# A change to a kernel

A Trainium2 kernel in raw Bass for eight cores. Each change is traced through the code before it is run; then its result is given, and at the end why.

## The inputs

From the reference program:

~~~python
kernel_name = 'mk_seq_postln_d1_jaxref_1024_1b75bf'
~~~

The reference program's inputs, by name, type and shape, before any split over the cores:

~~~text
L0_attn_x: float32 [8, 2048, 1024]
L0_attn_wq_w: float32 [1024, 1024]
L0_attn_wq_b: float32 [1024]
L0_attn_wk_w: float32 [1024, 1024]
L0_attn_wk_b: float32 [1024]
L0_attn_wv_w: float32 [1024, 1024]
L0_attn_wv_b: float32 [1024]
L0_attn_wo_w: float32 [1024, 1024]
L0_attn_wo_b: float32 [1024]
L0_ffn_wqkv: float32 [2, 1024, 1536]
L0_ffn_q_scale: float32 [2, 64]
L0_ffn_k_scale: float32 [2, 64]
L0_ffn_wo: float32 [2, 512, 1024]
L0_ffn_ln_g: float32 [2, 1024]
L0_ffn_ln_b: float32 [2, 1024]
L0_ffn_w1: float32 [2, 1024, 5460]
L0_ffn_b1: float32 [2, 5460]
L0_ffn_w2: float32 [2, 2730, 1024]
L0_ffn_b2: float32 [2, 1024]
~~~

## The kernel

This version passes the check below. Parts that the changes do not touch are left out, as marked.

~~~python
import contextlib
import collections
import itertools
import numpy as np
import ml_dtypes
import concourse.bass as bass
import concourse.mybir as mybir
from concourse.bass_utils import run_bass_kernel_spmd
F32 = mybir.dt.float32
BF16 = mybir.dt.bfloat16
AF = mybir.ActivationFunctionType
ALU = mybir.AluOpType
AX = mybir.AxisListType
BF = ml_dtypes.bfloat16
D = 1024
T = 2048
NT = T // 128
NF = D // 128
NP = 8
HD = 64
GSCALE = HD ** -0.5
LP = 4
WIN = 512
NW = T // WIN
HID = 2730
HIDP = 2816
NHC = HIDP // 128
QK_SCALE = 8.0
GOFF = 60.0
LOFF = 36.0
MASKED = -30000.0
SHUF_SWAP = [i ^ 1 for i in range(32)]
def _pair_perm():
    pp = np.empty(HD, np.int64)
    pp[0::2] = np.arange(32)
    pp[1::2] = np.arange(32) + 32
    return pp
def host_constants():
# ... lines 39 to 48 left out
    c["g_cos"] = np.tile(cos64, (2, 1)).astype(np.float32)
    c["g_sin"] = np.tile(sin64, (2, 1)).astype(np.float32)
# ... lines 51 to 57 left out
    def inter(even, odd):
        out = np.empty((64, T))
        out[0::2] = even; out[1::2] = odd
        return np.tile(out, (2, 1)).astype(np.float32)
# ... lines 62 to 70 left out
    ones2 = np.zeros((128, 128), np.float32)
# ... lines 72 to 75 left out
def prep_weights(inp):
# ... lines 77 to 79 left out
    def rows(a, k):
        m = a.shape[1]
        return np.ascontiguousarray(a.reshape(k, 128, m).transpose(1, 0, 2).reshape(128, k * m))
    def spread(v):
        return np.ascontiguousarray(np.broadcast_to(np.asarray(v).reshape(1, -1), (128, np.asarray(v).size)))
    wq = np.asarray(inp["L0_attn_wq_w"])[:, gperm]
    wk = np.asarray(inp["L0_attn_wk_w"])[:, gperm]
    wv = np.asarray(inp["L0_attn_wv_w"])
# ... lines 88 to 98 left out
    for l in range(2):
# ... lines 100 to 103 left out
        qs = np.tile(np.asarray(inp["L0_ffn_q_scale"][l])[perm], 2)
        ks = np.tile(np.asarray(inp["L0_ffn_k_scale"][l])[perm], 2)
# ... lines 106 to 118 left out
        w2p[:HID] = np.asarray(inp["L0_ffn_w2"][l])
        w[f"l{l}_w2"] = rows(w2p, NHC)
        w[f"l{l}_b2"] = spread(inp["L0_ffn_b2"][l])
    return w
class Step:
    def __init__(self):
        self.tr = self.qk = self.nk = self.mlp = self.w2 = None
        self.av, self.segs, self.done, self.ex = [], [], [], []
MM = {"V": 8, "K": 8, "Q": 8, "s": 1, "W": 8, "X": 8, "v": 8, "k": 8, "q": 8, "o": 4, "h": 8, "Y": 8}
PAIR_JOBS = [("K", 0), ("K", 1), ("s", 4), ("K", 2), ("s", 5), ("K", 3), ("s", 6), ("Q", 0), ("s", 7), ("Q", 1), ("s", 0),
             ("Q", 2), ("s", 1), ("Q", 3), ("s", 2), ("s", 3)]
LAYER_TILES = [[(4, 0, 0, 512)], [(5, 128, 0, 384), (7, 384, 384, 128)], [(6, 256, 0, 256), (1, 0, 256, 256)],
               [(3, 0, 0, 512)], [(2, 0, 0, 384), (0, 0, 384, 128)]]
def layer_units(w):
    if w > 0:
        return LAYER_TILES
    return [LAYER_TILES[0], LAYER_TILES[1], LAYER_TILES[2][:1]]
class Plan:
    def __init__(self):
        self.steps, self.jobs, self.units, self.chunks = [], [], [], []
        self.queue, self.open, self.pend = [], None, []
        self.later = collections.defaultdict(list)
        self.ended, self.banks = {}, []
        self.wide, self.turn = False, 0
        self.norms = []
        self.lns = []
        self.load()
        self.attention()
        self.layer(0)
        self.layer(1)
        self.index = {j: g for g, j in enumerate(self.jobs)}
    def bank(self, job):
        if self.wide:
            self.turn = (self.turn + 1) % 4
            return 4 + self.turn
        return 13 - max(6, self.banks[-1]) if self.banks else 6
    def now(self):
        return len(self.steps)
    def push(self, kind, l, a, b, ready=0):
        self.queue.append((ready, (kind, l, a, b)))
        self.queue.sort(key=lambda j: "ho".find(j[1][0]) % 3)
    def step(self, mm=0, qk=None, tr=None, mlp=None, w2=None, nk=None):
        s = Step()
        now = self.now()
        s.tr, s.qk, s.mlp, s.w2, s.nk = tr, qk, mlp, w2, nk
        while mm > 0:
            if self.open is None:
                i = next((i for i, (ready, _) in enumerate(self.queue) if ready <= now), None)
                if i is None or (len(s.done) > 1 and not self.wide):
                    break
                job = self.queue.pop(i)[1]
                self.open = [len(self.jobs), 0, MM[job[0]]]
                self.jobs.append(job)
                self.banks.append(self.bank(job))
            g, m0, end = self.open
            m1 = end if self.jobs[g][0] == "h" else min(end, m0 + mm)
            s.segs.append((g, m0, m1))
            mm -= 2 if self.jobs[g][0] == "h" else m1 - m0
            if m1 == end:
                s.done.append(g)
                self.open = None
            else:
                self.open[1] = m1
        if qk is not None:
            self.pend.append(qk)
        first = qk is not None and self.pend and self.units[self.pend[0]][2] and self.units[self.pend[0]][0] > 0
        while len(self.pend) > (3 if first else 2) or (qk is None and nk is None and self.pend and not s.av):
            s.av.append(self.pend.pop(0))
            first = False
        s.ex = self.later.pop(now, [])
        if self.lns and self.lns[0][0] <= now:
            _, l, t = self.lns[0]
            if t < 2 or ("h", l, t - 2, 0) in self.ended:
                self.lns.pop(0)
                s.ex.append(("L2", l + 1, t))
                self.push("h", l, t, 0, now + (3 if t < 12 else 2))
        self.steps.append(s)
        for g in s.done:
            self.ended[self.jobs[g]] = now
            self.follow(self.jobs[g], now)
        for u in s.av:
            if self.units[u][-1]:
                self.closed(self.units[u][0], now)
        return s
    def mm_left(self):
        return sum(2 if j[0] == "h" else MM[j[0]] for _, j in self.queue) + (self.open[2] - self.open[1] if self.open else 0)
    def follow(self, job, now):
        kind, l, a, b = job
        if kind == "s" and b == 3:
            self.later[now + 1].append(("G1", 0, a))
            self.later[now + 3].append(("G2", 0, a))
        elif kind == "W" and b == 1:
            self.later[now + 1].append(("L1", 0, a))
            self.later[now + 3].append(("L2", 0, a))
            self.push("X", 0, a, 0, now + 6)
        elif kind == "o" and b == 1:
            self.later[now + (4 if a < 12 else 3)].append(("L1", l + 1, a))
            self.lns.append((now + (6 if a < 12 else 5), l, a))
        elif kind in "kq":
            self.later[now + 1].append(("SQ", l, job))
            if kind == "q":
                self.norms.append((now + 2, l, a, b))
    def closed(self, n, now):
        kind, l, a, b = self.chunks[n]
        if kind == "g" and a == NP - 1:
            for t in range(4 * b, 4 * b + 4):
                for h in range(2):
                    self.push("W", 0, t, h, now + (8 if b < 3 else 4))
        elif kind == "l" and b == LP - 1 and a < NW - 1:
            for i in range(4):
                for h in range(2):
                    self.push("o", l, 4 * a + i, h, now + 3 + 4 * i)
    def load(self):
        for i in range(NT + 1):
# ... lines 233 to 242 left out
            while self.queue:
                self.step(8)
        for t in range(4):
            self.push("V", 0, t, 1)
            if t < 2:
                self.push("s", 0, 0, 7 - 4 * t)
        while self.queue:
            self.step(8)
    def attention(self):
        for p in range(NP):
            if p < 4:
                for t in range(4 * p + 4, min(4 * p + 8, NT)):
                    self.push("V", 0, t, 1)
            if p < NP - 1:
                for kind, c in PAIR_JOBS:
                    self.push(kind, 0, p + 1, c)
            total = self.mm_left()
            given = 0
            for j in range(4):
                n = len(self.chunks)
                self.chunks.append(("g", 0, p, j))
                for kt in range(NT):
                    u = len(self.units)
                    self.units.append((n, kt, kt == 0, kt == NT - 1))
                    s = 16 * j + kt
                    if p < NP - 1:
                        want = min(total, -(-total * (s + 1) // 56))
                        self.step(want - given, qk=u)
                        given = want
                    else:
                        self.step(5, qk=u)
            assert p == NP - 1 or self.mm_left() == 0, (p, self.mm_left())
        while self.pend:
            self.step(8)
    def window_jobs(self, l, w):
        for c in range(LP):
            self.push("k", l, w, c)
            self.push("q", l, w, c)
            if c > 0 and c < 3:
                self.push("v", l, w, 2 * c - 2)
                self.push("v", l, w, 2 * c - 1)
    def norm(self, mm):
        if self.norms and self.norms[0][0] <= self.now():
            _, l, w, c = self.norms.pop(0)
            u = len(self.units)
            self.units.append((None, (l, w, c), False, False))
            self.later[self.now() + 1].append(("F", l, (w, c)))
            self.ended[("n", l, w, c)] = self.now()
            self.step(mm, nk=u)
# ... lines 292 to 348 left out
    def unit_ready(self, l, w, c):
        need = ("n", l, w, c)
        if self.wide and self.open is not None or ("v", l, w, 3) not in self.ended:
            return False
        return need in self.ended and self.ended[need] + 2 < self.now()
class Sems:
    def __init__(self, nc, es):
        self.nc, self.es = nc, es
    def add(self, *names):
        for n in names:
            self.__setattr__(n, self.es.enter_context(self.nc.semaphore(n)))
class Mem:
    pass
class Count:
    def __init__(self):
        self.n = 0
    def up(self):
        self.n += 1
        return 1
def build_nc():
    nc = bass.Bass("TRN2", target_bir_lowering=False)
    X = nc.dram_tensor("x", [T, D], F32, kind="ExternalInput").ap()
    OUT = nc.dram_tensor("out", [T, D], F32, kind="ExternalOutput").ap()
    dins = {}
    def din(name, shape, dt=F32):
        dins[name] = nc.dram_tensor(name, list(shape), dt, kind="ExternalInput").ap()
# ... lines 375 to 387 left out
    spill_x2 = nc.dram_tensor("spill_x2", [T, D], F32, kind="Internal").ap()
    spill_x3 = nc.dram_tensor("spill_x3", [T, D], F32, kind="Internal").ap()
    spill_x1 = [nc.dram_tensor(f"spill_x1{l}", [T + 1, D], F32, kind="Internal").ap() for l in range(2)]
    plan = Plan()
    JOBS, INDEX, UNITS, CHUNKS, STEPS = plan.jobs, plan.index, plan.units, plan.chunks, plan.steps
    before, last, evicted, nv, ns = [], {}, [], 0, 0
    for g, job in enumerate(JOBS):
        before.append(last.get(plan.banks[g]))
        last[plan.banks[g]] = g
        if job[0] in "hY":
# ... lines 398 to 403 left out
    NU = len(UNITS)
# ... lines 405 to 413 left out
    NM = len(mlp_order[0])
    def mlp_pair(i):
        if i < 9:
            return i % 3, i - 3 if i >= 3 else None
        p = (i - 9) % 4
        if i - 9 >= 4:
            return p, i - 4
        return p, 6 + p if p < 3 else None
# ... lines 422 to 424 left out
    with es:
        KB = 1024
        base = 3
        arena = es.enter_context(nc.sbuf_tensor("ARENA", [128, (207 - base) * KB // 4], F32)).ap()
        s = Sems(nc, es)
        m = Mem()
        def at(kb, elems, dt, p0=0, pn=128):
            size = 4 if dt == F32 else 2
            e0 = int((kb - base) * KB) // size
            return arena.bitcast(dt)[p0:p0 + pn, e0:e0 + elems]
        def small(name, cols, dt=F32):
            return es.enter_context(nc.sbuf_tensor(name, [128, cols], dt)).ap()
        ident = small("ident_s", 128, BF16)
        tri = small("tri_s", 512, BF16)
        ones2 = small("ones2_s", 128, BF16)
        bqk = small("bqk_s", 4 * NP)
# ... lines 441 to 453 left out
        PS = es.enter_context(nc.psum_tensor("PS", [128, 4096], F32)).ap()
        PSB = PS.bitcast(BF16)
        def bank(b, n=1):
            return PS[:, b * 512:(b + n) * 512]
        def bank16(b):
            return PSB[:, b * 1024:(b + 1) * 1024]
# ... lines 460 to 463 left out
        m.XIN = [at(83 + 4 * i, D, F32) for i in range(4)]
# ... lines 465 to 467 left out
        m.WV = [at(131 + 8 * i, NF * 512, BF16) for i in range(2)]
        m.WO = at(131, NF * D, BF16)
        m.COS, m.SIN = at(147, T, F32), at(155, T, F32)
        m.XR = [at(147 + 4 * i, D, F32) for i in range(4)]
        m.WQK = [at(163 + 4 * i, NF * 256, BF16) for i in range(2)]
        m.XB = [at(163 + 2 * i, D, BF16) for i in range(2)]
        m.BO = at(167, D, F32)
        m.TA = [at(171 + 4 * i, 512, F32) for i in range(2)]
        m.TB = [at(173 + 4 * i, 512, F32) for i in range(2)]
        m.SQ = [at(179 + i, 512, BF16) for i in range(2)]
        m.P = [at(181 + 2 * i, D, BF16) for i in range(3)]
        m.RAB = [at(187 + 4 * i, 1024, F32) for i in range(2)]
        m.RA = [at(187 + 4 * i, 512, F32) for i in range(2)]
        m.RB = [at(189 + 4 * i, 512, F32) for i in range(2)]
        m.R = [at(195 + 2 * i, 512, F32) for i in range(2)]
        m.BV = at(199, D, F32)
        m.LQK = at(35, NF * D, BF16)
        m.LV = at(51, NF * 512, BF16)
        m.LO = at(59, 4 * D, BF16)
# ... lines 487 to 517 left out
        D_x = [s.D_x0, s.D_x1, s.D_x2, s.D_x3]
# ... lines 519 to 529 left out
        def exps(u):
            kind, l, a, b = CHUNKS[UNITS[u][0]]
            if valued[u] % 4 < 3:
                return m.P[valued[u] % 4]
            return P4[2 if kind == "l" else int(a >= 4)]
        def job_done(e, *job):
            e.wait_ge(s.T_pj, INDEX[job] + 1)
        def job_evicted(e, g):
            eng, n = evicted[g]
            if eng == "V":
                e.wait_ge(s.V_pj, n)
            else:
                e.wait_ge(s.S_pj, n)
        rope = {j: r for r, j in enumerate(j for j in JOBS if j[0] in "KQ")}
        rope_job = {r: j for j, r in rope.items()}
        def rope_index(p, idx):
            return rope[("Q", 0, p, idx) if idx < 4 else ("K", 0, p, idx - 4)]
        def lrope(l, w, r):
            return 32 * l + 8 * w + r
        def tab_ready(e, l, w):
            e.wait_ge(D_tab[w], 16 * ((2 * l + 1 + (w == 3)) if w % 2 else l + 1))
        def sums_used(e, n):
            if n < 32:
                e.wait_ge(s.P_ot, n + 1)
            else:
                e.wait_ge(s.V_ot, n - 31)
        def ln_index(stage, t):
            return 16 * stage + t
        def after_w2(e, l):
            e.wait_ge(s.T_w2, 16 * (l + 1))
        def sync_program(e):
            for i in range(2):
                e.dma_start(out=m.XIN[i], in_=X[i * 128:(i + 1) * 128, :]).then_inc(D_x[i], 16)
            e.dma_start(out=ident, in_=dins["ident"]).then_inc(s.D_c, 16)
            e.dma_start(out=tri, in_=dins["tri"]).then_inc(s.D_c, 16)
            e.dma_start(out=ones2, in_=dins["ones2"]).then_inc(s.D_c, 16)
            e.dma_start(out=bqk, in_=dins["bqk"]).then_inc(s.D_c, 16)
            for i in range(2, 4):
                e.dma_start(out=m.XIN[i], in_=X[i * 128:(i + 1) * 128, :]).then_inc(D_x[i], 16)
            e.dma_start(out=m.BV, in_=dins["bv"]).then_inc(s.D_bv, 16)
            for l in range(2):
                e.dma_start(out=sc[l], in_=dins[f"l{l}_sc"]).then_inc(s.D_sc, 16)
                e.dma_start(out=m.SR[l], in_=dins[f"l{l}_sr"]).then_inc(s.D_sc, 16)
            e.dma_start(out=m.COS, in_=dins["g_cos"]).then_inc(s.D_cs, 16)
            e.dma_start(out=m.SIN, in_=dins["g_sin"]).then_inc(s.D_cs, 16)
            for i in range(4, NT):
                e.wait_ge(s.V_xc, i - 3)
                e.dma_start(out=m.XIN[i % 4], in_=X[i * 128:(i + 1) * 128, :]).then_inc(D_x[i % 4], 16)
            for l in range(2):
                e.dma_start(out=spill_x1[l][0:1, 512:1024], in_=dins["zrow"]).then_inc(s.D_z, 16)
            e.wait_ge(s.T_av, 384)
            e.dma_start(out=m.TAB[0], in_=dins["xpos"][0]).then_inc(s.D_tab0, 16)
            job_done(e, "Q", 0, NP - 1, 3)
            e.dma_start(out=m.BO, in_=dins["bo"]).then_inc(s.D_bo, 16)
            e.wait_ge(s.V_rb, 64)
            for t in range(4):
                e.dma_start(out=m.XR[t], in_=X[t * 128:(t + 1) * 128, :]).then_inc(D_xr[t], 16)
            for t in range(NT):
                e.wait_ge(s.V_ln, ln_index(0, t) + 1)
                e.dma_start(out=spill_x2[t * 128:(t + 1) * 128, :], in_=m.XR[t % 4]).then_inc(D_st[t % 4], 16)
                if t + 4 < NT:
                    e.wait_ge(s.P_xb, t + 1)
                    e.wait_ge(D_st[t % 4], 16 * (t // 4 + 1))
                    e.dma_start(out=m.XR[t % 4], in_=X[(t + 4) * 128:(t + 5) * 128, :]).then_inc(D_xr[t % 4], 16)
            for l in range(2):
                sync_layer(e, l)
            for i in range(4):
                e.wait_ge(D_st[i], 16 * 12)
            for i in range(3):
                e.wait_ge(D_ms[i], 16 * (12 if i == 0 else 10))
        def sync_layer(e, l):
# ... lines 601 to 622 left out
            for w in range(NW):
# ... lines 624 to 626 left out
                for t in range(4 * w, 4 * w + 4):
                    e.wait_ge(s.V_pj, evicted[INDEX[("o", l, t, 1)]][1])
                    e.dma_start(out=spill_x1[l][t * 128 + 1:(t + 1) * 128 + 1, :], in_=m.XR[t % 4]).then_inc(D_st[t % 4], 16)
                    e.wait_ge(D_st[t % 4], 16 * (k0 + t // 4 + 1))
                    if t == 0:
                        e.wait_ge(s.D_z, 32)
# ... lines 633 to 646 left out
            for t in range(NT):
# ... lines 648 to 656 left out
                if t + 3 < NT:
# ... lines 658 to 660 left out
                    e.dma_start(out=m.XM[t % 3], in_=spill_x1[l][(t + 3) * 128 + 1:(t + 4) * 128 + 1, :]).then_inc(D_mx[t % 3], 16)
                if l == 1 and t + 4 < NT:
                    e.wait_ge(s.P_xr, 32 + t + 1)
                    e.dma_start(out=m.X2R[t % 4], in_=spill_x2[(t + 4) * 128:(t + 5) * 128, :]).then_inc(D_y[t % 4], 16)
        def gpsimd_program(e):
            own, sq, xr, xb = Count(), Count(), Count(), Count()
            e.dma_start(out=m.WV[0], in_=dins["wv"][0]).then_inc(s.D_wv0, 16)
            e.dma_start(out=m.WQK[0], in_=dins["wqk"][0]).then_inc(s.D_qk0, 16)
            e.memset(m.Vall[:, :, 64:128], 1.0).then_inc(s.P_one, 1)
            e.dma_start(out=m.WV[1], in_=dins["wv"][1]).then_inc(s.D_wv1, 16)
            e.dma_start(out=m.WQK[1], in_=dins["wqk"][1]).then_inc(s.D_qk1, 16)
            normed = {}
            added = {}
            mtile = [0, 0]
            w1_next = [4, 4]
            for now, st in enumerate(STEPS):
                if st.qk is not None:
                    n, i = UNITS[st.qk][:2]
                    kind, l, a, b = CHUNKS[n]
                    if kind == "g" and b == 0 and i == 3:
                        gpsimd_weights(e, a)
                    if kind == "g" and a == NP - 1 and b == 0 and i == 6:
                        for t in range(4):
                            e.wait_ge(s.D_bo, 16)
                            e.wait_ge(D_xr[t], 16)
                            e.tensor_tensor(m.XR[t], m.XR[t], m.BO, ALU.add).then_inc(s.P_xr, xr.up())
                    if kind == "l" and b == 0 and i == 0 and a < NW - 1:
                        gpsimd_fold(e, l, a + 1)
                for g in st.done:
                    kind, l, a, b = JOBS[g]
                    if kind in "KQ":
                        r = rope[JOBS[g]]
                        dst = (m.KT if kind == "K" else m.QT)[a % 2][:, b * 512:(b + 1) * 512]
                        e.wait_ge(s.V_ra, r + 1)
                        e.wait_ge(s.V_rb, r + 1)
                        e.tensor_tensor(dst, m.TA[r % 2], m.TB[r % 2], ALU.add).then_inc(s.P_kq, 1)
                        if r >= 2:
                            k0, _, p0, c0 = rope_job[r - 2]
                            job_done(e, "s", 0, p0, c0 + (4 if k0 == "K" else 0))
                        e.wait_ge(s.P_kq, r + 1)
                        e.tensor_tensor(m.SQ[r % 2], dst, dst, ALU.mult).then_inc(s.P_sq, sq.up())
                    elif kind in "kq":
                        r = lrope(l, a, 2 * b + (kind == "q"))
                        tab = m.TAB[a][:, (1536 if kind == "k" else 512):(2048 if kind == "k" else 1024)]
                        e.wait_ge(s.V_ta, r + 1)
                        job_evicted(e, g)
                        e.wait_ge(s.P_tab, 8 * l + 2 * (a + 1))
                        if r >= 4:
                            e.wait_ge(s.V_kq, r - 3)
                        e.tensor_tensor(m.TR[r % 4], m.TB[r % 2], tab, ALU.mult).then_inc(s.P_own, own.up())
                        e.wait_ge(s.P_own, own.n)
                        e.tensor_tensor(m.TR[r % 4], m.TA[r % 2], m.TR[r % 4], ALU.add).then_inc(s.P_ab, 1)
# ... lines 713 to 725 left out
                for n, h in normed.pop(now, []):
# ... lines 727 to 729 left out
                    if h == 0:
                        e.tensor_tensor(oa, m.RA[n % 2][0:64, :], m.R[n % 2][0:64, :], ALU.mult).then_inc(s.P_own, own.up())
                    else:
                        e.wait_ge(s.P_own, own.n)
                        e.wait_ge(s.P_sq, sq.n)
                        e.wait_ge(s.P_xr, xr.n)
                        e.wait_ge(s.P_xb, xb.n)
                        e.tensor_tensor(ob, m.RB[n % 2][64:128, :], m.R[n % 2][64:128, :], ALU.mult).then_inc(s.P_ot, 1)
                        e.wait_ge(s.P_ot, n + 1)
                for what, stage, t in st.ex:
                    if what == "L2" and stage == 0:
                        e.wait_ge(s.V_ln, ln_index(0, t) + 1)
                        if t >= 2:
                            job_done(e, "X", 0, t - 2, 0)
                        e.tensor_copy(m.XB[t % 2], m.XR[t % 4]).then_inc(s.P_xb, xb.up())
                        if t + 4 < NT:
                            added.setdefault(now + 3, []).append(t + 4)
                for t in added.pop(now, []):
                    e.wait_ge(D_xr[t % 4], 16 * (t // 4 + 1))
                    e.tensor_tensor(m.XR[t % 4], m.XR[t % 4], m.BO, ALU.add).then_inc(s.P_xr, xr.up())
                if st.mlp is not None:
                    l, cc, b = st.mlp
# ... lines 752 to 763 left out
                if st.w2 is not None:
# ... lines 765 to 773 left out
                    else:
                        e.tensor_tensor(m.XM[t % 3], m.XM[t % 3], m.B2, ALU.add).then_inc(s.P_own, own.up())
                        e.wait_ge(D_y[t % 4], 16 * (t // 4 + 1))
                        e.wait_ge(s.P_own, own.n)
# ... lines 778 to 783 left out
        def gpsimd_weights(e, p):
            if p + 2 < NP:
                job_done(e, "Q", 0, p, 3)
                e.dma_start(out=m.WQK[p % 2], in_=dins["wqk"][p + 2]).then_inc(D_qk[p % 2], 16)
            if p == 3:
                job_done(e, "V", 0, 15, 1)
                e.dma_start(out=m.WO, in_=dins["wo"]).then_inc(s.D_wo, 16)
            if p == 4:
                e.wait_ge(s.T_av, 256)
                e.dma_start(out=m.LQK, in_=dins["l0_wqk"]).then_inc(s.D_lw, 16)
                e.dma_start(out=m.LV, in_=dins["l0_wv"]).then_inc(s.D_lw, 16)
        def gpsimd_layer(e, l):
            if l == 0:
                job_done(e, "W", 0, 15, 1)
            else:
                after_w2(e, 0)
            gpsimd_fold(e, l, 0)
            e.memset(m.vall[:, :, 64:128], 1.0).then_inc(s.P_lone, 1)
        def gpsimd_fold(e, l, w):
            e.wait_ge(s.D_sc, 64)
            tab_ready(e, l, w)
            for k in (3, 1):
                tab = m.TAB[w][:, k * 512:(k + 1) * 512]
                e.tensor_scalar(tab, tab, sc[l][:, k:k + 1], None, ALU.mult).then_inc(s.P_tab, 1)
        def tensor_program(e):
            mtile = [0, 0]
            e.wait_ge(s.D_c, 64)
            for st in STEPS:
                if st.tr is not None:
                    i = st.tr
                    e.wait_ge(s.V_xc, i + 1)
                    if i >= 2:
                        e.wait_ge(s.S_xt, i - 1)
                    for c in range(NF):
                        k = e.transpose(bank16(i % 2)[:, c * 128:(c + 1) * 128], m.XC[i % 3][:, c * 128:(c + 1) * 128], ident)
                    k.then_inc(s.T_tr, 1)
                if st.qk is not None:
                    tensor_scores(e, st.qk)
                if st.nk is not None:
                    tensor_sums(e, st.nk)
                for g, m0, m1 in st.segs:
                    tensor_job(e, g, m0, m1)
                for u in st.av:
                    tensor_values(e, u)
                if st.mlp is not None:
                    l, cc, b = st.mlp
                    i = mtile[l]
                    mtile[l] += 1
                    tensor_hidden(e, l, i, cc, b)
                if st.w2 is not None:
                    tensor_output(e, *st.w2)
        def tensor_scores(e, u):
            n, i, first, final = UNITS[u]
            kind, l, a, b = CHUNKS[n]
            S = bank(2 * (u % 2), 2)
            if u >= 2:
                e.wait_ge(s.S_exp, u - 1)
            else:
                e.wait_ge(s.S_xt, NT)
            if kind == "g":
                if b == 0 and i == 0:
# ... lines 845 to 847 left out
                e.matmul(S[:, 512:1024], kt[64:128, i * 128:(i + 1) * 128], q[64:128, :],
                         start=True, stop=True).then_inc(s.T_qk, 1)
            else:
                if i == 0:
# ... lines 852 to 864 left out
        def masked(w, i):
            if i == 0 or (i == 2 and w == 0):
                return [(0, 0, 128)]
            if i in (1, 2):
                return [(0, 0, 128), (384, 0 if i == 1 else 256, 128)]
            return [(384, 256, 128)] if i == 3 else [(256, 256, 256)]
        def tensor_sums(e, u):
            l, w, c = UNITS[u][1]
            S = bank(2 * (u % 2), 2)
            r = lrope(l, w, 2 * c)
            e.wait_ge(s.S_exp, u - 1)
            if u in layer_u0 and l == 1:
                e.wait_ge(s.V_w2, 16)
            e.wait_ge(s.S_sq, r + 2)
            e.matmul(S[:, 0:512], ones2, m.SQL[r % 4], start=True, stop=True)
            e.matmul(S[:, 512:1024], ones2, m.SQL[r % 4 + 1], start=True, stop=True).then_inc(s.T_qk, 1)
        def tensor_values(e, u):
            n, i, first, final = UNITS[u]
            kind, l, a, b = CHUNKS[n]
            P = exps(u)
# ... lines 885 to 912 left out
        def tensor_job(e, g, m0, m1):
# ... lines 914 to 924 left out
            if kind == "V":
                if m0 == 0:
                    e.wait_ge(s.S_xt, a + 1)
                    e.wait_ge(D_wv[b], 16)
                for c in range(m0, m1):
                    k = e.matmul(out, m.XW[a // 4][:, c, (a % 4) * 128:(a % 4 + 1) * 128], m.WV[b][:, c * 512:(c + 1) * 512],
                                 start=c == 0, stop=c == 7)
            elif kind in "KQ":
                if m0 == 0:
                    e.wait_ge(s.S_xt, 4 * b + 4)
                    e.wait_ge(D_qk[a % 2], 16 * (a // 2 + 1))
                col = 128 if kind == "K" else 0
                for c in range(m0, m1):
                    k = e.matmul(out, m.WQK[a % 2][:, c * 256 + col:c * 256 + col + 128], m.XW[b][:, c, :],
                                 start=c == 0, stop=c == 7)
            elif kind == "s":
                r = rope_index(a, b)
                e.wait_ge(s.P_sq, r + 1)
                k = e.matmul(out, ones2, m.SQ[r % 2], start=True, stop=True)
            elif kind == "W":
                if m0 == 0:
                    e.wait_ge(s.P_ot, 28 + a // 4 + 1)
                    e.wait_ge(s.D_wo, 16)
                for c in range(m0, m1):
                    k = e.matmul(out, m.OT[c][:, a * 128:(a + 1) * 128], m.WO[:, c * D + b * 512:c * D + (b + 1) * 512],
                                 start=c == 0, stop=c == 7)
            elif kind in "XhY":
                if m0 == 0:
# ... lines 953 to 1021 left out
            k.then_inc(s.T_w2, 1)
        def vector_program(e):
            own = Count()
            guard = Count()
            mtile = [0, 0]
            sums, recips, outs = {}, {}, {}
            e.memset(tiny, 1e-30).then_inc(s.V_cst, 1)
            e.memset(eps, 1e-5).then_inc(s.V_cst, 1)
            for now, st in enumerate(STEPS):
                if st.tr is not None:
                    i = st.tr
                    e.wait_ge(D_x[i % 4], 16 * (i // 4 + 1))
                    if i >= 3:
                        e.wait_ge(s.T_tr, i - 2)
                    e.tensor_copy(m.XC[i % 3], m.XIN[i % 4]).then_inc(s.V_xc, 1)
                for n in outs.pop(now, []):
                    kind, l, a, b = CHUNKS[n]
                    if a >= 2:
                        job_done(e, "o", l, 4 * a - 5, 1)
                    e.wait_ge(s.S_rc, n - 31)
                    e.tensor_tensor(m.oT[a % 2][b][0:64, :], m.RA[n % 2][0:64, :], m.R[n % 2][0:64, :], ALU.mult)
                    e.tensor_tensor(m.oT[a % 2][b][64:128, :], m.RB[n % 2][64:128, :], m.R[n % 2][64:128, :],
                                    ALU.mult).then_inc(s.V_ot, 1)
                for u in (u for u in st.av if UNITS[u][3]):
                    n = UNITS[u][0]
                    e.wait_ge(s.T_av, valued[u] + 1)
                    if n >= 2:
                        sums_used(e, n - 2)
                    e.tensor_copy(m.RAB[n % 2], bank(4, 2)).then_inc(s.V_oe, 1)
                    if CHUNKS[n][0] == "l":
                        outs.setdefault(now + (1 if CHUNKS[n][2:] == (NW - 1, LP - 1) else 2), []).append(n)
# ... lines 1053 to 1072 left out
                for what, a, b in st.ex:
                    if what == "G1":
                        p = b
                        x = mx[p % 2]
                        e.wait_ge(s.V_pj, evicted[INDEX[("s", 0, p, 3)]][1])
                        e.reduce_max(mk, x[:, 4:8], axis=AX.X).then_inc(s.V_g, guard.up())
                        e.wait_ge(s.V_g, guard.n)
                        e.tensor_scalar(gprod, x[:, 0:4], mk, None, ALU.mult).then_inc(s.V_g, guard.up())
                        e.wait_ge(s.V_g, guard.n)
                        e.tensor_copy(gsw[0:64, :], gprod[64:128, :]).then_inc(s.V_g, guard.up())
                        e.tensor_copy(gsw[64:128, :], gprod[0:64, :]).then_inc(s.V_g, guard.up())
                        e.wait_ge(s.V_g, guard.n)
                        e.tensor_tensor(gc, gprod, gsw, ALU.max).then_inc(s.V_g, guard.up())
                    elif what == "G2":
                        e.wait_ge(s.S_gg, 2 * (b + 1))
                        e.tensor_scalar(gbias[b % 2], gc, -1.01 * GSCALE, GOFF, ALU.mult, ALU.add).then_inc(s.V_g, guard.up())
                    elif what == "F":
                        vector_final(e, a, *b)
# ... lines 1091 to 1094 left out
                if st.mlp is not None:
# ... lines 1096 to 1105 left out
                    e.scalar_tensor_tensor(m.H2[b][cc], bank(2 * mlp_pair(i)[0]), b1c[:, cc:cc + 1], m.GL[j % 3],
                                           ALU.add, ALU.mult).then_inc(s.V_h2, 1)
                if st.w2 is not None:
                    l, t = st.w2
                    e.wait_ge(s.T_w2, 16 * l + t + 1)
                    e.wait_ge(s.P_xr, 16 + 16 * l + t + 1)
                    e.tensor_tensor(m.XM[t % 3], bank(2 * (t % 3), 2), m.XM[t % 3], ALU.add).then_inc(s.V_w2, 1)
                    if l == 1:
                        e.wait_ge(s.V_w2, 16 + t + 1)
                        for h in range(2):
                            e.bn_stats(stats[t % 4][:, 6 * h:6 * h + 6], m.XM[t % 3][:, h * 512:(h + 1) * 512]).then_inc(s.V_own, own.up())
                    if l == 0 and t == NT - 1:
                        vector_layer(e, 1)
        def vector_layer(e, l):
            if l == 0:
                job_done(e, "Q", 0, NP - 1, 3)
            else:
                e.wait_ge(s.T_g, NM)
            e.memset(m.XW[0][:, 4:8, 0:1], 0.0).then_inc(s.V_x0, 1)
        def vector_bound(e, l, own):
            e.wait_ge(s.D_sc, 64)
            for k in range(2):
                e.reduce_max(lm[:, k:k + 1], m.SR[l][:, 64 * k:64 * k + 64], axis=AX.X,
                             apply_absolute_value=True).then_inc(s.V_own, own.up())
            e.wait_ge(s.V_own, own.n)
            e.tensor_tensor(lbias[l], lm[:, 0:1], lm[:, 1:2], ALU.mult).then_inc(s.V_own, own.up())
            e.wait_ge(s.V_own, own.n)
            e.tensor_scalar(lbias[l], lbias[l], -1.02 * QK_SCALE, LOFF, ALU.mult, ALU.add).then_inc(s.V_lb, 1)
        def vector_mean(e, stage, t, own):
            k = ln_index(stage, t)
            st = stats[t % 4]
            if stage in (1, 2):
                e.wait_ge(D_sh[t % 4], 16 * (4 * (stage - 1) + t // 4 + 1))
                e.bn_stats(st[:, 6:12], m.XR[t % 4][:, 512:1024]).then_inc(s.V_own, own.up())
            e.wait_ge(s.V_own, own.n)
            if k >= 4:
                e.wait_ge(s.V_ln, k - 3)
            e.bn_aggr(mv[t % 4], st).then_inc(s.V_mv, 1)
        def vector_norm(e, stage, t, own):
            k = ln_index(stage, t)
            e.wait_ge(s.S_rs, k + 1)
            if stage in (0, 3):
                z = m.XR[t % 4] if stage == 0 else m.XM[t % 3]
                e.scalar_tensor_tensor(nmr[t % 4], mv[t % 4][:, 0:1], -1.0, rstd[t % 4], ALU.mult, ALU.mult).then_inc(s.V_own, own.up())
                e.wait_ge(s.V_own, own.n)
                e.tensor_scalar(z, z, rstd[t % 4], nmr[t % 4], ALU.mult, ALU.add).then_inc(s.V_ln, 1)
                return
            l = stage - 1
            e.wait_ge(s.D_lc, 48 * (l + 1))
            e.wait_ge(s.V_ln, k)
            e.scalar_tensor_tensor(m.LNT, m.XR[t % 4], mv[t % 4][:, 0:1], m.LG, ALU.subtract, ALU.mult).then_inc(s.V_own, own.up())
            e.wait_ge(s.V_own, own.n)
            if t >= 2:
                job_done(e, "h", l, t - 2, 0)
            e.scalar_tensor_tensor(m.HB[t % 2], m.LNT, rstd[t % 4], m.LB, ALU.mult, ALU.add).then_inc(s.V_ln, 1)
        def vector_job(e, g, own):
            kind, l, a, b = JOBS[g]
# ... lines 1163 to 1167 left out
            if kind in "kq":
# ... lines 1169 to 1174 left out
                if r >= 2:
                    e.wait_ge(s.P_ab, r - 1)
                    e.wait_ge(s.S_sq, r - 1)
                e.scalar_tensor_tensor(m.TA[r % 2], src, sc[l][:, k:k + 1], tab, ALU.mult, ALU.mult).then_inc(s.V_ta, 1)
                e.stream_shuffle(m.TB[r % 2], src, SHUF_SWAP).then_inc(s.V_pj, 1)
                return
            if kind == "V":
                if a == 0 and b == 0:
                    e.wait_ge(s.D_bv, 16)
                for k in range(4):
                    p = 4 * b + k
# ... lines 1186 to 1189 left out
            elif kind in "KQ":
# ... lines 1191 to 1193 left out
                if r == 0:
                    e.wait_ge(s.D_cs, 32)
                if r >= 2:
                    e.wait_ge(s.P_kq, r - 1)
                e.scalar_tensor_tensor(m.TA[r % 2], src, bqk[:, b0:b0 + 1], m.COS[:, cols], ALU.add, ALU.mult).then_inc(s.V_ra, 1)
                e.stream_shuffle(m.TB[r % 2], src, SHUF_SWAP).then_inc(s.V_pj, 1)
                e.wait_ge(s.V_pj, evicted[g][1])
                e.scalar_tensor_tensor(m.TB[r % 2], m.TB[r % 2], bqk[:, b0 + 8:b0 + 9], m.SIN[:, cols],
                                       ALU.add, ALU.mult).then_inc(s.V_rb, 1)
            elif kind == "s":
                e.reduce_max(mx[a % 2][:, b:b + 1], src, axis=AX.X).then_inc(s.V_pj, 1)
            elif kind == "W":
# ... lines 1206 to 1208 left out
                e.wait_ge(s.V_pj, evicted[g][1])
                e.bn_stats(stats[a % 4][:, 6 * b:6 * b + 6], z).then_inc(s.V_own, own.up())
            elif kind == "X":
                w, i = divmod(a, 4)
# ... lines 1213 to 1228 left out
            elif kind == "o":
# ... lines 1230 to 1232 left out
                if b == 0:
                    e.wait_ge(s.V_pj, evicted[g][1])
                    e.bn_stats(stats[a % 4][:, 0:6], z).then_inc(s.V_own, own.up())
        def vector_final(e, l, w, c):
            e.wait_ge(s.S_ri, sums_of.index(sum_unit[(l, w, c)]) + 1)
            for i, dst in enumerate((m.kT[w % 3][c], m.qT[w % 2][c])):
                r = lrope(l, w, 2 * c + i)
                e.wait_ge(s.P_ab, r + 1)
                e.scalar_tensor_tensor(dst, m.RI[:, 512 * i:512 * i + 512], 1e12, m.TR[r % 4], ALU.min, ALU.mult).then_inc(s.V_kq, 1)
        def scalar_program(e):
            own = Count()
# ... lines 1244 to 1247 left out
            for st in STEPS:
# ... lines 1249 to 1253 left out
                if st.qk is not None:
# ... lines 1255 to 1259 left out
                    if kind == "g" and i == 3:
                        if CHUNKS[n] == ("g", 0, 0, 0):
                            e.wait_ge(s.S_xt, NT)
                        if CHUNKS[n] == ("g", 0, 4, 0):
                            e.wait_ge(s.V_pj, evicted[INDEX[("V", 0, NT - 1, 1)]][1])
                    if kind == "g":
                        if first:
# ... lines 1267 to 1281 left out
                if st.nk is not None:
# ... lines 1283 to 1288 left out
                    e.wait_ge(s.T_qk, u + 1)
                    e.activation(m.RI, bank(2 * (u % 2), 2), AF.Ln, bias=tiny).then_inc(s.S_exp, 1)
                    e.wait_ge(s.S_exp, u + 1)
                    e.activation(m.RI, m.RI, AF.Exp, scale=-0.5).then_inc(s.S_ri, 1)
# ... lines 1293 to 1302 left out
                for n in closed:
                    p = n % 2
                    e.wait_ge(s.V_oe, n + 1)
                    sums_used(e, n - 2)
                    e.activation(m.R[p][0:64, :], m.RA[p][64:128, :], AF.Ln).then_inc(s.S_own, own.up())
                    e.activation(m.R[p][64:128, :], m.RB[p][0:64, :], AF.Ln).then_inc(s.S_own, own.up())
                    e.wait_ge(s.S_own, own.n)
                    e.activation(m.R[p], m.R[p], AF.Exp, scale=-1.0).then_inc(s.S_rc, 1)
                closed = [UNITS[u][0] for u in st.av if UNITS[u][3] and CHUNKS[UNITS[u][0]][0] == "l"]
                for what, a, b in st.ex:
                    if what == "G1":
                        e.wait_ge(s.V_g, 6 * b + 5)
                        e.activation(gc, gc, AF.Ln, bias=tiny).then_inc(s.S_gg, gg.up())
                        e.wait_ge(s.S_gg, gg.n)
                        e.activation(gc, gc, AF.Exp, scale=0.5).then_inc(s.S_gg, gg.up())
                    elif what == "L1":
                        k = ln_index(a, b)
                        e.wait_ge(s.V_mv, k + 1)
                        e.activation(rstd[b % 4], mv[b % 4][:, 1:2], AF.Ln, bias=eps).then_inc(s.S_own, own.up())
                        e.wait_ge(s.S_own, own.n)
                        e.activation(rstd[b % 4], rstd[b % 4], AF.Exp, scale=-0.5).then_inc(s.S_rs, 1)
# ... lines 1324 to 1386 left out
~~~

## The check

Each version is built for the chip and then run in the instruction-level simulator with its race detector on. The run must end, and the outputs must be finite and agree with the reference within bounds. A version can fail by a data race, a semaphore race, a deadlock, NaN or inf, wrong values, a read of memory that it has not written, or a refusal by the build. The simulator fills memory that was never written with NaN and refuses most reads of bytes that still belong to an earlier tile.

## Change 1, to the kernel above

~~~diff
--- before.py
+++ after.py
@@ -125,8 +125,8 @@
         self.tr = self.qk = self.nk = self.mlp = self.w2 = None
         self.av, self.segs, self.done, self.ex = [], [], [], []
 MM = {"V": 8, "K": 8, "Q": 8, "s": 1, "W": 8, "X": 8, "v": 8, "k": 8, "q": 8, "o": 4, "h": 8, "Y": 8}
-PAIR_JOBS = [("K", 0), ("K", 1), ("s", 4), ("K", 2), ("s", 5), ("K", 3), ("s", 6), ("Q", 0), ("s", 7), ("Q", 1), ("s", 0),
-             ("Q", 2), ("s", 1), ("Q", 3), ("s", 2), ("s", 3)]
+PAIR_JOBS = [("K", 0), ("K", 1), ("K", 2), ("s", 4), ("K", 3), ("s", 5), ("Q", 0), ("s", 6), ("Q", 1), ("s", 7),
+             ("Q", 2), ("s", 0), ("Q", 3), ("s", 1), ("s", 2), ("s", 3)]
 LAYER_TILES = [[(4, 0, 0, 512)], [(5, 128, 0, 384), (7, 384, 384, 128)], [(6, 256, 0, 256), (1, 0, 256, 256)],
                [(3, 0, 0, 512)], [(2, 0, 0, 384), (0, 0, 384, 128)]]
 def layer_units(w):
@@ -139,6 +139,7 @@
         self.queue, self.open, self.pend = [], None, []
         self.later = collections.defaultdict(list)
         self.ended, self.banks = {}, []
+        self.left = {}
         self.wide, self.turn = False, 0
         self.norms = []
         self.lns = []
@@ -166,14 +167,17 @@
                 i = next((i for i, (ready, _) in enumerate(self.queue) if ready <= now), None)
                 if i is None or (len(s.done) > 1 and not self.wide):
                     break
-                job = self.queue.pop(i)[1]
+                job = self.queue[i][1]
+                if job[0] in "KQsV" and qk is not None and self.left.get(self.bank(job), -2) + 1 > now:
+                    break
+                self.queue.pop(i)
                 self.open = [len(self.jobs), 0, MM[job[0]]]
                 self.jobs.append(job)
                 self.banks.append(self.bank(job))
             g, m0, end = self.open
-            m1 = end if self.jobs[g][0] == "h" else min(end, m0 + mm)
+            m1 = end if self.jobs[g][0] in "hX" else min(end, m0 + mm)
             s.segs.append((g, m0, m1))
-            mm -= 2 if self.jobs[g][0] == "h" else m1 - m0
+            mm -= 2 if self.jobs[g][0] in "hX" else m1 - m0
             if m1 == end:
                 s.done.append(g)
                 self.open = None
@@ -195,6 +199,7 @@
         self.steps.append(s)
         for g in s.done:
             self.ended[self.jobs[g]] = now
+            self.left[self.banks[g]] = now + (2 if self.jobs[g][0] in "KQ" else 1)
             self.follow(self.jobs[g], now)
         for u in s.av:
             if self.units[u][-1]:
@@ -249,31 +254,38 @@
         while self.queue:
             self.step(8)
     def attention(self):
-        for p in range(NP):
+        for p in range(NP - 2):
             if p < 4:
                 for t in range(4 * p + 4, min(4 * p + 8, NT)):
                     self.push("V", 0, t, 1)
-            if p < NP - 1:
-                for kind, c in PAIR_JOBS:
-                    self.push(kind, 0, p + 1, c)
-            total = self.mm_left()
-            given = 0
-            for j in range(4):
+            for kind, c in PAIR_JOBS:
+                self.push(kind, 0, p + 1, c)
+            self.pairs([(p, j) for j in range(4)], 54, 3)
+        for kind, c in PAIR_JOBS:
+            self.push(kind, 0, NP - 1, c)
+        self.pairs([(6, 0), (6, 1)], 28, 4)
+        for p, j in ((7, 0), (7, 1), (6, 2), (7, 2), (6, 3), (7, 3)):
+            n = len(self.chunks)
+            self.chunks.append(("g", 0, p, j))
+            for kt in range(NT):
+                u = len(self.units)
+                self.units.append((n, kt, kt == 0, kt == NT - 1))
+                self.step(3, qk=u)
+        while self.pend:
+            self.step(8)
+    def pairs(self, chunks, steps, most):
+        total = self.mm_left()
+        given = 0
+        for s, ((p, j), kt) in enumerate(itertools.product(chunks, range(NT))):
+            if kt == 0:
                 n = len(self.chunks)
                 self.chunks.append(("g", 0, p, j))
-                for kt in range(NT):
-                    u = len(self.units)
-                    self.units.append((n, kt, kt == 0, kt == NT - 1))
-                    s = 16 * j + kt
-                    if p < NP - 1:
-                        want = min(total, -(-total * (s + 1) // 56))
-                        self.step(want - given, qk=u)
-                        given = want
-                    else:
-                        self.step(5, qk=u)
-            assert p == NP - 1 or self.mm_left() == 0, (p, self.mm_left())
-        while self.pend:
-            self.step(8)
+            u = len(self.units)
+            self.units.append((n, kt, kt == 0, kt == NT - 1))
+            want = min(total, -(-total * (s + 1) // steps))
+            self.step(min(most, want - given), qk=u)
+            given = total - self.mm_left()
+        assert self.mm_left() == 0, (chunks, self.mm_left())
     def window_jobs(self, l, w):
         for c in range(LP):
             self.push("k", l, w, c)
@@ -474,7 +486,7 @@
         m.BO = at(167, D, F32)
         m.TA = [at(171 + 4 * i, 512, F32) for i in range(2)]
         m.TB = [at(173 + 4 * i, 512, F32) for i in range(2)]
-        m.SQ = [at(179 + i, 512, BF16) for i in range(2)]
+        m.SQ = [at(k, 512, BF16) for k in (179, 180, 205, 206)]
         m.P = [at(181 + 2 * i, D, BF16) for i in range(3)]
         m.RAB = [at(187 + 4 * i, 1024, F32) for i in range(2)]
         m.RA = [at(187 + 4 * i, 512, F32) for i in range(2)]
@@ -558,23 +570,24 @@
         def after_w2(e, l):
             e.wait_ge(s.T_w2, 16 * (l + 1))
         def sync_program(e):
+            e.dma_start(out=ident, in_=dins["ident"]).then_inc(s.D_id, 16)
             for i in range(2):
                 e.dma_start(out=m.XIN[i], in_=X[i * 128:(i + 1) * 128, :]).then_inc(D_x[i], 16)
-            e.dma_start(out=ident, in_=dins["ident"]).then_inc(s.D_c, 16)
-            e.dma_start(out=tri, in_=dins["tri"]).then_inc(s.D_c, 16)
-            e.dma_start(out=ones2, in_=dins["ones2"]).then_inc(s.D_c, 16)
-            e.dma_start(out=bqk, in_=dins["bqk"]).then_inc(s.D_c, 16)
+            e.dma_start(out=m.BV, in_=dins["bv"]).then_inc(s.D_bv, 16)
             for i in range(2, 4):
                 e.dma_start(out=m.XIN[i], in_=X[i * 128:(i + 1) * 128, :]).then_inc(D_x[i], 16)
-            e.dma_start(out=m.BV, in_=dins["bv"]).then_inc(s.D_bv, 16)
+            for i in range(4, NT):
+                e.wait_ge(s.V_xc, i - 3)
+                e.dma_start(out=m.XIN[i % 4], in_=X[i * 128:(i + 1) * 128, :]).then_inc(D_x[i % 4], 16)
+                if i == 4:
+                    e.dma_start(out=ones2, in_=dins["ones2"]).then_inc(s.D_c, 16)
+                    e.dma_start(out=bqk, in_=dins["bqk"]).then_inc(s.D_c, 16)
+                    e.dma_start(out=tri, in_=dins["tri"]).then_inc(s.D_c, 16)
+                    e.dma_start(out=m.COS, in_=dins["g_cos"]).then_inc(s.D_cs, 16)
+                    e.dma_start(out=m.SIN, in_=dins["g_sin"]).then_inc(s.D_cs, 16)
             for l in range(2):
                 e.dma_start(out=sc[l], in_=dins[f"l{l}_sc"]).then_inc(s.D_sc, 16)
                 e.dma_start(out=m.SR[l], in_=dins[f"l{l}_sr"]).then_inc(s.D_sc, 16)
-            e.dma_start(out=m.COS, in_=dins["g_cos"]).then_inc(s.D_cs, 16)
-            e.dma_start(out=m.SIN, in_=dins["g_sin"]).then_inc(s.D_cs, 16)
-            for i in range(4, NT):
-                e.wait_ge(s.V_xc, i - 3)
-                e.dma_start(out=m.XIN[i % 4], in_=X[i * 128:(i + 1) * 128, :]).then_inc(D_x[i % 4], 16)
             for l in range(2):
                 e.dma_start(out=spill_x1[l][0:1, 512:1024], in_=dins["zrow"]).then_inc(s.D_z, 16)
             e.wait_ge(s.T_av, 384)
@@ -667,13 +680,17 @@
             e.dma_start(out=m.WV[0], in_=dins["wv"][0]).then_inc(s.D_wv0, 16)
             e.dma_start(out=m.WQK[0], in_=dins["wqk"][0]).then_inc(s.D_qk0, 16)
             e.memset(m.Vall[:, :, 64:128], 1.0).then_inc(s.P_one, 1)
-            e.dma_start(out=m.WV[1], in_=dins["wv"][1]).then_inc(s.D_wv1, 16)
-            e.dma_start(out=m.WQK[1], in_=dins["wqk"][1]).then_inc(s.D_qk1, 16)
             normed = {}
             added = {}
             mtile = [0, 0]
             w1_next = [4, 4]
             for now, st in enumerate(STEPS):
+                if st.tr == 8:
+                    e.wait_ge(D_x[0], 48)
+                    e.dma_start(out=m.WV[1], in_=dins["wv"][1]).then_inc(s.D_wv1, 16)
+                if st.tr == 12:
+                    e.wait_ge(D_x[0], 64)
+                    e.dma_start(out=m.WQK[1], in_=dins["wqk"][1]).then_inc(s.D_qk1, 16)
                 if st.qk is not None:
                     n, i = UNITS[st.qk][:2]
                     kind, l, a, b = CHUNKS[n]
@@ -694,11 +711,11 @@
                         e.wait_ge(s.V_ra, r + 1)
                         e.wait_ge(s.V_rb, r + 1)
                         e.tensor_tensor(dst, m.TA[r % 2], m.TB[r % 2], ALU.add).then_inc(s.P_kq, 1)
-                        if r >= 2:
-                            k0, _, p0, c0 = rope_job[r - 2]
+                        if r >= 4:
+                            k0, _, p0, c0 = rope_job[r - 4]
                             job_done(e, "s", 0, p0, c0 + (4 if k0 == "K" else 0))
                         e.wait_ge(s.P_kq, r + 1)
-                        e.tensor_tensor(m.SQ[r % 2], dst, dst, ALU.mult).then_inc(s.P_sq, sq.up())
+                        e.tensor_tensor(m.SQ[r % 4], dst, dst, ALU.mult).then_inc(s.P_sq, sq.up())
                     elif kind in "kq":
                         r = lrope(l, a, 2 * b + (kind == "q"))
                         tab = m.TAB[a][:, (1536 if kind == "k" else 512):(2048 if kind == "k" else 1024)]
@@ -807,7 +824,7 @@
                 e.tensor_scalar(tab, tab, sc[l][:, k:k + 1], None, ALU.mult).then_inc(s.P_tab, 1)
         def tensor_program(e):
             mtile = [0, 0]
-            e.wait_ge(s.D_c, 64)
+            e.wait_ge(s.D_id, 16)
             for st in STEPS:
                 if st.tr is not None:
                     i = st.tr
@@ -931,6 +948,8 @@
                                  start=c == 0, stop=c == 7)
             elif kind in "KQ":
                 if m0 == 0:
+                    if a == 0:
+                        e.wait_ge(s.D_c, 48)
                     e.wait_ge(s.S_xt, 4 * b + 4)
                     e.wait_ge(D_qk[a % 2], 16 * (a // 2 + 1))
                 col = 128 if kind == "K" else 0
@@ -940,7 +959,7 @@
             elif kind == "s":
                 r = rope_index(a, b)
                 e.wait_ge(s.P_sq, r + 1)
-                k = e.matmul(out, ones2, m.SQ[r % 2], start=True, stop=True)
+                k = e.matmul(out, ones2, m.SQ[r % 4], start=True, stop=True)
             elif kind == "W":
                 if m0 == 0:
                     e.wait_ge(s.P_ot, 28 + a // 4 + 1)
@@ -1028,8 +1047,7 @@
             e.memset(tiny, 1e-30).then_inc(s.V_cst, 1)
             e.memset(eps, 1e-5).then_inc(s.V_cst, 1)
             for now, st in enumerate(STEPS):
-                if st.tr is not None:
-                    i = st.tr
+                for i in ((0, 1, 2) if st.tr == 0 else () if st.tr is None or st.tr + 2 >= NT else (st.tr + 2,)):
                     e.wait_ge(D_x[i % 4], 16 * (i // 4 + 1))
                     if i >= 3:
                         e.wait_ge(s.T_tr, i - 2)
~~~

### Trace

1. Hunks in order.
- `PAIR_JOBS` is reordered: three K jobs come first, and `("s", 3)` stays last.
- `Plan.left` is added, with a new `break` in `step` that delays K, Q, s and V jobs by bank (6 or 7). `X` now runs whole at cost 2.
- `attention` is rewritten: pairs 0 to 5 go through `pairs(..., 54, 3)`. Pair 7's jobs run under `pairs([(6, 0), (6, 1)], 28, 4)`. Chunks of pairs 7 and 6 then alternate, beginning with `(7, 0)`.
- `m.SQ` grows from 2 to 4 slots (KB 179, 180, 205, 206), with `% 4` in gpsimd and tensor.
- `sync_program` is reordered: `ident` uses `D_id`, and `ones2`, `bqk`, `tri` use `D_c`. The `WV[1]` and `WQK[1]` loads move into the steps.
- Tensor waits for `D_id` 16, and for `D_c` 48 before pair 0's K/Q jobs. The vector cast into `m.XC` runs two steps ahead.

2. SQ slots. 512 BF16 is 1024 bytes, so slot 3 spans KB 206 to 207, exactly the arena's end. `BV` ends at 203. Any tenant of 205 to 207 would be among the omitted buffer lines, so an overlap cannot be tested here. Reuse: gpsimd's write for r waits for the `s` job of r-4. In the new order r=4 (Q0) follows s4, r=5 follows s5, r=6 follows s6 and r=7 follows s7. K0 of the next pair (r=8) needs s0 of this pair, which is earlier. `e.wait_ge(s.P_sq, r + 1)` orders the read, so these lines close.

3. Constants. Three DMAs on `D_c` give 48, and the wait is 48, a full total, so it does not rest on DMA order. `bqk` is read by vector after the K/Q product, which follows that wait on TensorE. `D_id` has one DMA and the wait is 16. The lines that name the semaphores are left out and the diff does not alter them, so whether `D_id` exists there cannot be read. Other readers of `D_c`, if any, are also unseen.

4. Moved loads and casts. `WV[1]` is waited on through `D_wv[b]` and `WQK[1]` through `D_qk[a % 2]`, each with its own semaphore. At `st.tr == 8` gpsimd waits `D_x[0]` 48, the third load of slot 0 (tile 8). At 12 it waits 64, tile 12. The sync stream issues tile 8 after `V_xc` 5, and vector casts tiles 0, 1, 2 at step 0 and then `tr+2`. The cast of tile i waits `T_tr` i-2, that is, transpose i-3, issued one step earlier. No cycle appears in those lines.

5. KT and QT. Pair 7 writes `KT[1]` and `QT[1]` while pair 6 runs. Pair 5's score matmuls precede the pair 7 K jobs on TensorE. The Trainium skill states that MATMULs complete in program order, and `T_pj` then carries the order to vector and gpsimd. Pairs 6 and 7 use opposite parities, so both can be live during the alternation.

6. The new stall. A finished K or Q at step n sets `left = n + 2`, so its bank reopens at n+3. An s job reopens it at n+2. `bank` alternates 6 and 7 outside wide mode, and the short circuit on `"KQsV"` avoids moving `turn`. Call the banks A and B. In pair 7's queue K0 is A, K1 B, K2 A, s4 B, K3 A, s5 B, and so on: every later K or Q falls on A.

7. Does pair 0 fit in its 64 steps? Total is 4 V jobs (32) plus 72 = 104, wanted over 54 steps, at most 3 a step. About 29 steps bring it through K2. Each further A job has a period near 5, so Q3 ends near 54 and s3 near 57. Then G1 is near 58 and G2 near 60, before the next pair at 64. Pairs 3 to 5 carry only 72 and are lighter. These close.

8. Pair 7 in 32 steps, step numbers counted from chunk `(6, 0)`. The cumulative want is `-(-72 * (s + 1) // 28)`: 3, 6, 8, 11, 13, 16, 18, 21, 24, 26, ...
- K0 ends at 2, K1 at 5, K2 at 8 (24 done). A reopens at 11.
- Step 9: s4 on B (25 done), then K3 hits the `break`. Step 10 stalls too.
- Steps 11 and 12: K3 at 4 each, done at 12 (33). A reopens at 15. Step 13: s5.
- The period of 4 repeats: Q0 ends at 16, Q1 at 20, Q2 at 24, Q3 at 28 (69 done), with s6 at 17, s7 at 21, s0 at 25.
- Step 29: s1 on B (70). s2 needs A, which opens at 31. Step 30 stalls.
- Step 31: mm = min(4, 2) = 2. s2 on A gives 71. `len(s.done) > 1` is false with one entry, and s3 on B (open at 31) gives 72.
The assertion `self.mm_left() == 0` holds with no step to spare.

9. Where do G1 and G2 fall for pair 7? `follow` puts `("G1", 0, a)` at `now + 1` and `("G2", 0, a)` at `now + 3`: steps 32 and 34. Step 32 is already the first unit of chunk `(7, 0)`, since the loop over `(7, 0), (7, 1), (6, 2), ...` starts immediately. The old schedule had pair 6's full 64 steps, with want met at 56, so G2 preceded the first exponential of pair 7.

10. Can the scalar engine get through step 32? Its program handles `if st.qk is not None:` before the `for what, a, b in st.ex:` loop. So the exponential of unit `(7, 0), kt=0` is issued before G1's `e.activation(gc, gc, AF.Ln, bias=tiny).then_inc(s.S_gg, ...)`. That exponential needs pair 7's `gbias[1]`, which vector writes only in G2 after `e.wait_ge(s.S_gg, 2 * (b + 1))`, that is, 16. The count reaches 16 only by pair 7's two scalar activations, which stand behind the exponential in the same strict-FIFO engine stream.

11. Is the exponential's wait certain? The lines after `if first:` are left out. `gbias` is written on VectorE and is the per-pair bias; the Trainium skill states that engines are ordered only through semaphores, so the first unit of a pair needs such a wait, and `V_g` is the only counter G2 raises (6 a pair: five in G1, one in G2). With pair 7 that is 48, while vector can reach only 47 before `S_gg` 16. Scalar waits for vector's G2, G2 waits for scalar's G1, and G1 sits after the waiting exponential: a cycle. Were there no wait, the stale read of `gbias[1]` would be a fault of another kind, not a pass.

12. Do later interleavings add more? `sums_used` and `RAB[n % 2]` go by chunk number n, and `R[n % 2]` likewise, so order (7,0), (7,1), (6,2) does not change their parity. `closed` for pair 7, window 0 can push `W` while pair 6 window 0 is already finished; each later window b has (6, b) ahead of (7, b). No earlier failure is shown.

13. Weighing. The SQ slots, constants and load moves close on printed waits, apart from omitted declarations such as `D_id`. The certain fault is the schedule: the bank stall pushes s3 to step 31, so pair 7's first exponential precedes the G1 that produces its bias. The forecast is that the scalar, vector and then tensor engines stop at that point for ever.

Verdict before the run: it deadlocks (chance of passing: 8 in 100).

### Result

The version deadlocked.

~~~text
DeadlockException: Deadlock detected!
simulate(): machine quiescent with 5 timeline(s) still parked — deadlock:
  Core 0: DVE waits for ACT, ACT waits for DVE.
  Core 0: DVE is stuck at I-16982 (EventSemaphore, just before kernel.py:1106): S_gg (Sem164) is 14 and must be >= 16. ACT I-20935 (Activation, kernel.py:1333) would add 1, but comes 4 instructions after I-20931, where ACT is stuck; 1 more instruction would add to it.
  Core 0: ACT is stuck at I-20931 (EventSemaphore, just before kernel.py:1287): V_g (Sem180) is 47 and must be >= 48. DVE I-16983 (TensorScalarPtr, kernel.py:1106) would add 1, but comes 1 instruction after I-16982, where DVE is stuck.
  Core 0: SP is stuck at I-96 (EventSemaphore, just before kernel.py:602): V_ln (Sem182) is 0 and must be >= 1. DVE I-17029 (TensorScalarPtr, kernel.py:1169) would add 1, but comes 47 instructions after I-16982, where DVE is stuck; 63 more instructions would add to it.
  Core 0: PL is stuck at I-1214 (EventSemaphore, just before kernel.py:748): V_rc (Sem177) is 100 and must be >= 104. DVE I-16985 (Reciprocal, kernel.py:1090) would add 1, but comes 3 instructions after I-16982, where DVE is stuck; 27 more instructions would add to it.
  Core 0: PE is stuck at I-6134 (EventSemaphore, just before kernel.py:864): S_exp (Sem158) is 416 and must be >= 417. ACT I-20933 (Activation, kernel.py:1287) would add 1, but comes 2 instructions after I-20931, where ACT is stuck; 271 more instructions would add to it.
~~~

## Trying a fix

Steps 9 to 11 found it: ACT needs `V_g` 48 (at 47), DVE needs `S_gg` 16 (at 14). Chunk `(7, 0)` must follow G2, so `(6, 2)` moves ahead. The new order also breaks two TensorE orders: W's fixed `P_ot` count, and X queued behind the next W batch.

~~~diff
--- before.py
+++ after.py
@@ -158,5 +158,5 @@
     def push(self, kind, l, a, b, ready=0):
         self.queue.append((ready, (kind, l, a, b)))
-        self.queue.sort(key=lambda j: "ho".find(j[1][0]) % 3)
+        self.queue.sort(key=lambda j: "hoX".find(j[1][0]) % 4)
     def step(self, mm=0, qk=None, tr=None, mlp=None, w2=None, nk=None):
         s = Step()
@@ -265,5 +265,5 @@
             self.push(kind, 0, NP - 1, c)
         self.pairs([(6, 0), (6, 1)], 28, 4)
-        for p, j in ((7, 0), (7, 1), (6, 2), (7, 2), (6, 3), (7, 3)):
+        for p, j in ((6, 2), (7, 0), (7, 1), (7, 2), (6, 3), (7, 3)):
             n = len(self.chunks)
             self.chunks.append(("g", 0, p, j))
@@ -963,5 +963,5 @@
             elif kind == "W":
                 if m0 == 0:
-                    e.wait_ge(s.P_ot, 28 + a // 4 + 1)
+                    e.wait_ge(s.P_ot, CHUNKS.index(("g", 0, NP - 1, a // 4)) + 1)
                     e.wait_ge(s.D_wo, 16)
                 for c in range(m0, m1):
~~~

G1 and G2 fall at steps 32 and 34, and `(7, 0)` starts at 48. Window 0's W now waits for `P_ot` 28, its own chunk, where 29 needed later TensorE work. A ready X precedes W, so Pool's wait for X t-2 cannot hold back the `XR` tile that a queued W needs. The left-out layer planning and the buffer overlays under live pair 6 data remain the risk; a second hidden fault is quite possible. Chance of passing: 57 in 100.

The patched version deadlocked.

~~~text
DeadlockException: Deadlock detected!
simulate(): machine quiescent with 5 timeline(s) still parked — deadlock:
  Core 0: PL waits for an instruction of its own.
  Core 0: PL is stuck at I-1409 (EventSemaphore, just before kernel.py:727): P_tab (Sem193) is 2 and must be >= 4. PL I-1465 (TensorScalarPtr, kernel.py:824) would add 1, but comes 56 instructions after this wait, on the same engine; 13 more instructions would add to it.
  Core 0: DVE is stuck at I-17478 (EventSemaphore, just before kernel.py:1196): P_ab (Sem194) is 8 and must be >= 9. PL I-1413 (TensorTensor, kernel.py:729) would add 1, but comes 4 instructions after I-1409, where PL is stuck; 55 more instructions would add to it.
[cut]
~~~

### A second try, on top of the first

The first cycle is gone; a second fault shows, in the layer phase. Pool's `k` branch for layer 0, window 1 needs `P_tab` 8 * 0 + 2 * 2 = 4, but has 2. Its `gpsimd_fold` comes at the first unit of the preceding window's first chunk, later in Pool's own stream; vector waits for `P_ab` 9 behind it. So window 1's first `k` job was planned ahead of window 0's first unit. The layer planner is left out (the message is cut too), so the source is likely the altered W and X supply: the alternation, `X` at cost 2, and the first try's X priority. A repair must hand the layer its former queue. Restoring pair 7's contiguous chunks, five matmuls a step, and X's former cost and order does so, and keeps the stall, SQ ring, compressed pair 7 jobs and load moves.

~~~diff
--- before.py
+++ after.py
@@ -158,5 +158,5 @@
     def push(self, kind, l, a, b, ready=0):
         self.queue.append((ready, (kind, l, a, b)))
-        self.queue.sort(key=lambda j: "hoX".find(j[1][0]) % 4)
+        self.queue.sort(key=lambda j: "ho".find(j[1][0]) % 3)
     def step(self, mm=0, qk=None, tr=None, mlp=None, w2=None, nk=None):
         s = Step()
@@ -176,7 +176,7 @@
                 self.banks.append(self.bank(job))
             g, m0, end = self.open
-            m1 = end if self.jobs[g][0] in "hX" else min(end, m0 + mm)
+            m1 = end if self.jobs[g][0] == "h" else min(end, m0 + mm)
             s.segs.append((g, m0, m1))
-            mm -= 2 if self.jobs[g][0] in "hX" else m1 - m0
+            mm -= 2 if self.jobs[g][0] == "h" else m1 - m0
             if m1 == end:
                 s.done.append(g)
@@ -265,5 +265,5 @@
             self.push(kind, 0, NP - 1, c)
         self.pairs([(6, 0), (6, 1)], 28, 4)
-        for p, j in ((6, 2), (7, 0), (7, 1), (7, 2), (6, 3), (7, 3)):
+        for p, j in ((6, 2), (6, 3), (7, 0), (7, 1), (7, 2), (7, 3)):
             n = len(self.chunks)
             self.chunks.append(("g", 0, p, j))
@@ -271,5 +271,5 @@
                 u = len(self.units)
                 self.units.append((n, kt, kt == 0, kt == NT - 1))
-                self.step(3, qk=u)
+                self.step(5, qk=u)
         while self.pend:
             self.step(8)
~~~

Pair 7 again takes chunks 28 to 31 with its former budget, so W and X reach the layer as in the passing kernel, and window 0's first unit again precedes window 1's `k`. G2 at step 34 stays ahead of `(7, 0)` at 64, and the `P_ot` index gives 29 to 32 as before. What remains is a layer-phase user of the new SQ bytes at 205 and 206, or an unseen reader of the moved constants. Chance of passing: 86 in 100.

The patched version passed the check.

The pass confirms that `(7, 0)` after G2 ends the cycle and that this plan brings no `k` before its fold; it was not run on a chip. It cures the fault, but gives up the alternation, three matmuls a step and whole `X` jobs; none was tested alone. "A repair must hand the layer its former queue" claims too much: the message asks only that each fold come before its window's first `k` in Pool's stream, and moving the fold there is another candidate, untried, since the loads it waits for are in left-out lines. The layer's cause was guessed from left-out lines.

## Why change 1 failed

The rule that decides the first fault comes from the code and the message: two in-order streams each wait for an increment placed later in the other. The kernel before the change gave the next pair's jobs all 64 steps of the current pair, paced over 56, so G1 and G2 came before the next pair's first exponential.

The second fault, seen in the first try, is a wait on an increment that stands later in the same stream. Pool folds window `a + 1`'s tables at the first unit of window `a`, so the plan must not end a `k` job of window `a + 1` before that unit. No printed wait enforces this; the plan alone did. Which altered line broke it lies in left-out planner lines and was not isolated.

The Trainium skill states that ScalarE and VectorE queues are strict FIFO and names unsatisfiable semaphore waits as a cause of hangs, so a chip would hang too (not run).

The trace in hindsight. Steps 8 to 11 decided it, and the message bears them out.

Step 7 holds. For pair 0, K2 ends at step 28 and A reopens at 31; at most 3 matmuls a step then end K3 at 33. A period of 5 follows, so Q3 ends at 53 and s3 at 56, and G1 and G2 fall at 57 and 59, before step 64.

Step 12 missed a second block, recounted from the code and reached by no run. The `W` jobs of window 0 are ready 8 steps after `(7, 0)` closes, inside `(7, 1)`, and wait at `e.wait_ge(s.P_ot, 28 + a // 4 + 1)` for 29 finished chunks. In the changed order the 29th chunk is `(6, 2)`, whose score matmuls come later in TensorE's stream. In the patched version pair 7 again holds chunks 28 to 31, so the old count and the new index agree.

The trace also stopped at the attention phase and did not ask what the altered supply of `W` and `X` does to the layer; the first try showed a deadlock there.

The result settles step 11's doubt about the unseen wait: ACT is stuck on `V_g`. Steps 2 and 3 rested on left-out tenants and declarations; the patched version keeps those lines of the change and passed.

To carry over. When a change shortens the stretch in which one pair's jobs run ahead of its first use, recount the step of the last job plus every delayed follow-up, and compare it with the consumer's step and with the order of handlers inside one step. When it also reorders chunks, recount every wait that goes by chunk number and every later phase that relies on the plan for its order.
